# Weight streaming into the raw ring: later loads issued from the ScalarE queue inside the grid-cell loop

A Trainium2 kernel in raw Bass, reviewed for correctness before it was run.

## The reference

~~~python
import numpy as np
import jax
import jax.numpy as jnp
def _softmax(x, axis=-1):
    return jax.nn.softmax(x, axis=axis)
def _gelu(x):
    return jax.nn.gelu(x, approximate=True)
def _silu(x):
    return jax.nn.silu(x)
def _sigmoid(x):
    return jax.nn.sigmoid(x)
def _layernorm(x, axis=-1, eps=1e-05):
    m = jnp.mean(x, axis=axis, keepdims=True)
    v = jnp.var(x, axis=axis, keepdims=True)
    return (x - m) / jnp.sqrt(v + eps)
def _scatter_add(tgt, idx, src, axis=0):
    return tgt.at[idx].add(src)
def _segment_sum(src, seg, n):
    return jax.ops.segment_sum(src, seg, n)
kernel_name = 'mk_conv_preact_d4_conv_nchw16_r4_534e66'
def setup_inputs(seed: int=0):
    np.random.seed(seed)
    _w = jnp.asarray
    def _rec_inputs():
        import jax
        import jax.numpy as jnp
        _gk = jax.random.key(seed)
        x = -0.0005207 + 1.001 * jax.random.normal(jax.random.fold_in(_gk, 1), (8, 16, 32, 32), jnp.float32)
        return x
    x = _rec_inputs()
    def _L0_conv_setup():
        import jax, jax.numpy as jnp
        import numpy as np
        from jax import lax
        NUM_COLS = 4
        NUM_ROWS = 4
        C = 16
        K = 3
        B, H, Wd = (8, 32, 32)
        W_SCALE = 0.05
        def _cell(w, bias, ins):
            if len(ins) < 3:
                pad_shape = (ins[0].shape[0], (3 - len(ins)) * C) + ins[0].shape[2:]
                ins = ins + [jnp.zeros(pad_shape, dtype=ins[0].dtype)]
            x = jnp.concatenate(ins, axis=1)
            y = lax.conv_general_dilated(x, w, window_strides=(1, 1), padding='SAME', dimension_numbers=('NCHW', 'OIHW', 'NCHW'))
            y = jax.nn.relu(y + bias[None, :, None, None])
            right, up, down = jnp.split(y, 3, axis=1)
            return (right, up, down)
        key = jax.random.key(seed)
        k1, k2 = jax.random.split(key, 2)
        x = jax.random.normal(k1, (B, C, H, Wd), dtype=jnp.float32)
        W = jax.random.normal(k2, (NUM_COLS, NUM_ROWS, 3 * C, 3 * C, K, K), dtype=jnp.float32) * W_SCALE
        b = jnp.zeros((NUM_COLS, NUM_ROWS, 3 * C), dtype=jnp.float32)
        return {'input_tensor': x, 'W': W, 'b': b}
    _L0_conv_all = _L0_conv_setup()
    _L0_conv_in = {k: v for k, v in _L0_conv_all.items() if k in ('W', 'b')}
    del _L0_conv_all
    def _L1_conv_setup():
        import jax, jax.numpy as jnp
        import numpy as np
        KERNEL_SIZE = 3
        STRIDE = 1
        PADDING = 1
        key = jax.random.key(seed)
        k1, k2 = jax.random.split(key)
        x = jax.random.normal(k1, (16, 16, 128, 128), dtype=jnp.float32)
        K = jax.random.normal(k2, (3, 3, 16, 16), dtype=jnp.float32)
        return {'x': x, 'K': K}
    _L1_conv_all = _L1_conv_setup()
    _L1_conv_in = {k: v for k, v in _L1_conv_all.items() if k in ('K',)}
    del _L1_conv_all
    def _L2_conv_setup():
        import jax, jax.numpy as jnp
        import numpy as np
        key = jax.random.key(seed)
        uvs = jax.random.normal(key, (16, 16, 128, 64), dtype=jnp.float32)
        return {'uvs': uvs}
    _L2_conv_all = _L2_conv_setup()
    _L2_conv_in = {k: v for k, v in _L2_conv_all.items() if k in ()}
    del _L2_conv_all
    def _L3_conv_setup():
        import jax, jax.numpy as jnp
        import numpy as np
        from jax import lax
        NUM_COLS = 4
        NUM_ROWS = 4
        C = 16
        K = 3
        B, H, Wd = (8, 32, 32)
        W_SCALE = 0.05
        def _cell(w, bias, ins):
            if len(ins) < 3:
                pad_shape = (ins[0].shape[0], (3 - len(ins)) * C) + ins[0].shape[2:]
                ins = ins + [jnp.zeros(pad_shape, dtype=ins[0].dtype)]
            x = jnp.concatenate(ins, axis=1)
            y = lax.conv_general_dilated(x, w, window_strides=(1, 1), padding='SAME', dimension_numbers=('NCHW', 'OIHW', 'NCHW'))
            y = jax.nn.relu(y + bias[None, :, None, None])
            right, up, down = jnp.split(y, 3, axis=1)
            return (right, up, down)
        key = jax.random.key(seed)
        k1, k2 = jax.random.split(key, 2)
        x = jax.random.normal(k1, (B, C, H, Wd), dtype=jnp.float32)
        W = jax.random.normal(k2, (NUM_COLS, NUM_ROWS, 3 * C, 3 * C, K, K), dtype=jnp.float32) * W_SCALE
        b = jnp.zeros((NUM_COLS, NUM_ROWS, 3 * C), dtype=jnp.float32)
        return {'input_tensor': x, 'W': W, 'b': b}
    _L3_conv_all = _L3_conv_setup()
    _L3_conv_in = {k: v for k, v in _L3_conv_all.items() if k in ('W', 'b')}
    del _L3_conv_all
    return {'x': x, 'L0_conv_W': _L0_conv_in['W'], 'L0_conv_b': _L0_conv_in['b'], 'L1_conv_K': _L1_conv_in['K'], 'L3_conv_W': _L3_conv_in['W'], 'L3_conv_b': _L3_conv_in['b']}
def reference(x, L0_conv_W, L0_conv_b, L1_conv_K, L3_conv_W, L3_conv_b):
    import jax
    import jax.numpy as jnp
    def _L0_conv_ref(input_tensor, W, b):
        import jax, jax.numpy as jnp
        import numpy as np
        from jax import lax
        NUM_COLS = 4
        NUM_ROWS = 4
        C = 16
        K = 3
        B, H, Wd = (8, 32, 32)
        W_SCALE = 0.05
        def _cell(w, bias, ins):
            if len(ins) < 3:
                pad_shape = (ins[0].shape[0], (3 - len(ins)) * C) + ins[0].shape[2:]
                ins = ins + [jnp.zeros(pad_shape, dtype=ins[0].dtype)]
            x = jnp.concatenate(ins, axis=1)
            y = lax.conv_general_dilated(x, w, window_strides=(1, 1), padding='SAME', dimension_numbers=('NCHW', 'OIHW', 'NCHW'))
            y = jax.nn.relu(y + bias[None, :, None, None])
            right, up, down = jnp.split(y, 3, axis=1)
            return (right, up, down)
        outs = [None] * NUM_ROWS
        for col in range(NUM_COLS):
            for row in range(NUM_ROWS):
                if col == 0:
                    ins = [input_tensor] if row == 0 else [outs[row - 1][-1]]
                elif row == 0:
                    ins = [outs[row][0], outs[row + 1][1]]
                elif row == NUM_ROWS - 1:
                    ins = [outs[row][0], outs[row - 1][-1]]
                else:
                    ins = [outs[row][0], outs[row + 1][1], outs[row - 1][-1]]
                outs[row] = _cell(W[col, row], b[col, row], ins)
        return outs[-1][0]
    def _L1_conv_ref(x, K):
        import jax, jax.numpy as jnp
        import numpy as np
        KERNEL_SIZE = 3
        STRIDE = 1
        PADDING = 1
        k = KERNEL_SIZE
        C = x.shape[1]
        O = K.shape[-1]
        Kw = K.reshape(k * k * C, O).reshape(C, k, k, O)
        Kw = jnp.transpose(Kw, (1, 2, 0, 3))
        y = jax.lax.conv_general_dilated(x, Kw, window_strides=(STRIDE, STRIDE), padding=[(PADDING, PADDING), (PADDING, PADDING)], dimension_numbers=('NCHW', 'HWIO', 'NCHW'))
        P = x.shape[-1] + 2 * PADDING
        n_loop = len(range(0, P - k, STRIDE))
        out_size = (P - k) // STRIDE + 1
        idx = jnp.arange(out_size)
        m = (idx < n_loop).astype(y.dtype)
        y = y * m[:, None] * m[None, :]
        return y
    def _L2_conv_ref(uvs):
        import jax, jax.numpy as jnp
        import numpy as np
        u, v = jnp.split(uvs, 2, axis=1)
        left_gate = jax.nn.relu(jnp.sign(jnp.einsum('bkmd,bkd->bkm', u, v.sum(axis=2))))[..., None]
        right_gate = jax.nn.relu(jnp.sign(jnp.einsum('bknd,bkd->bkn', v, u.sum(axis=2))))[..., None]
        return jnp.concatenate([left_gate * u, right_gate * v], axis=1)
    def _L3_conv_ref(input_tensor, W, b):
        import jax, jax.numpy as jnp
        import numpy as np
        from jax import lax
        NUM_COLS = 4
        NUM_ROWS = 4
        C = 16
        K = 3
        B, H, Wd = (8, 32, 32)
        W_SCALE = 0.05
        def _cell(w, bias, ins):
            if len(ins) < 3:
                pad_shape = (ins[0].shape[0], (3 - len(ins)) * C) + ins[0].shape[2:]
                ins = ins + [jnp.zeros(pad_shape, dtype=ins[0].dtype)]
            x = jnp.concatenate(ins, axis=1)
            y = lax.conv_general_dilated(x, w, window_strides=(1, 1), padding='SAME', dimension_numbers=('NCHW', 'OIHW', 'NCHW'))
            y = jax.nn.relu(y + bias[None, :, None, None])
            right, up, down = jnp.split(y, 3, axis=1)
            return (right, up, down)
        outs = [None] * NUM_ROWS
        for col in range(NUM_COLS):
            for row in range(NUM_ROWS):
                if col == 0:
                    ins = [input_tensor] if row == 0 else [outs[row - 1][-1]]
                elif row == 0:
                    ins = [outs[row][0], outs[row + 1][1]]
                elif row == NUM_ROWS - 1:
                    ins = [outs[row][0], outs[row - 1][-1]]
                else:
                    ins = [outs[row][0], outs[row + 1][1], outs[row - 1][-1]]
                outs[row] = _cell(W[col, row], b[col, row], ins)
        return outs[-1][0]
    def _gn(v, G=8, eps=1e-05):
        B_, C_, H_, W_ = v.shape
        g = v.reshape(B_, G, C_ // G, H_, W_)
        m = jnp.mean(g, axis=(2, 3, 4), keepdims=True)
        s = jnp.var(g, axis=(2, 3, 4), keepdims=True)
        return ((g - m) / jnp.sqrt(s + eps)).reshape(v.shape)
    def _ln_c(v, eps=1e-06):
        m = jnp.mean(v, axis=1, keepdims=True)
        s = jnp.var(v, axis=1, keepdims=True)
        return (v - m) / jnp.sqrt(s + eps)
    def _ln_t(v, eps=1e-05):
        m = jnp.mean(v, axis=-1, keepdims=True)
        s = jnp.var(v, axis=-1, keepdims=True)
        return (v - m) / jnp.sqrt(s + eps)
    def _to_tokens(v):
        B_, C_, H_, W_ = v.shape
        return v.reshape(B_, C_, H_ * W_).transpose(0, 2, 1)
    def _from_tokens(t, like):
        B_, C_, H_, W_ = like.shape
        return t.transpose(0, 2, 1).reshape(B_, C_, H_, W_)
    x = x + _L0_conv_ref(_gn(x), L0_conv_W, L0_conv_b)
    x = x + _L1_conv_ref(_gn(x), L1_conv_K)
    x = x + _L2_conv_ref(_gn(x))
    x = x + _L3_conv_ref(_gn(x), L3_conv_W, L3_conv_b)
    return x
_drawn_inputs = setup_inputs
def setup_inputs(seed=0):
    import zlib
    import numpy as np
    out = dict(_drawn_inputs(seed))
    spreads = {'L0_conv_b': (0.0, 0.1), 'L3_conv_b': (0.0, 0.1)}
    factors = {}
    for name, (base, spread) in spreads.items():
        noise = np.random.default_rng([zlib.crc32(name.encode()), seed]).standard_normal(out[name].shape)
        drawn = base * np.exp(spread * noise) if base else spread * noise
        out[name] = jnp.asarray(drawn.astype(out[name].dtype))
    for name, factor in factors.items():
        out[name] = (out[name] * factor).astype(out[name].dtype)
    return out
~~~

## The kernel before

This version passed the check below.

Parts that the change does not touch are left out, as marked.

~~~python
from contextlib import ExitStack
import numpy as np
import concourse.bass as bass
from concourse import mybir
F32 = mybir.dt.float32
F16 = mybir.dt.float16
ALU = mybir.AluOpType
ACT = mybir.ActivationFunctionType
AX = mybir.AxisListType
COLS, ROWS = 4, 4
N_GRID = COLS * ROWS
C = 16
RIGHT, UP, DOWN = range(3)
IMAGES, SIDE = 8, 32
HALVES = 2
NI = IMAGES // HALVES
PAIRS = SIDE // 2
PITCH = SIDE + 2
STORED = PAIRS + 1
PIX = PAIRS * SIDE
Q = 2 * C
TAPS = 6
NINE = 9
W_SCALE = 256.0
GN_EPS = 1e-05
BANKS = 8
T_RING = 4
RAW_RING = 3
COPIED_COLS = (COLS - 1,)
COPIED_BY = ("dve", "dve", "dve", "act")
HIGH_ON_ACT = [(1, 1), (1, 2), (2, 1), (2, 2), (3, 0), (3, 2)]
NOT_PACKED = [(3, 1), (3, 2)]
AFTER = {(0, 0): [2], (0, 1): [3], (1, 0): [4], (1, 1): [5], (2, 1): [6], (3, 1): [7], (4, 1): [8], (5, 1): [16],
# ... lines 34 to 37 left out
BUSY_N = 256
ENTRY_BUSY = {0: 8}
CELL_BUSY = {(32, 1): 10}
ORDER = sorted(((c, r) for c in range(COLS) for r in range(ROWS)), key=lambda cr: (2 * cr[0] + cr[1], cr[0]))
# ... lines 42 to 45 left out
def streams_out(c, r):
    if c == COLS - 1:
        return [RIGHT] if r == ROWS - 1 else [DOWN]
    outs = [RIGHT] + [UP] * (r > 0) + [DOWN] * (r < ROWS - 1)
    return outs[1:] + outs[:1] if len(outs) == 3 else outs
def copied(c, r):
    return [DOWN] if c in COPIED_COLS and DOWN in streams_out(c, r) else []
def target(c, r, stream):
    return {RIGHT: (c + 1, r), UP: (c + 1, r - 1), DOWN: (c, r + 1)}[stream]
IN_PLACE, TWO_PACKED, THREE, THREE_PACKED = range(4)
def scheme(c, r):
    plain = (c, r) in NOT_PACKED
    return {1: IN_PLACE, 2: TWO_PACKED, 3: THREE if plain else THREE_PACKED}[len(streams_in(c, r))]
def places(c, r, stream):
    ins = streams_in(c, r)
    i = ins.index(stream)
    return [(0, i, 0), (1, i, 1)]
def products(how):
    def taps(rows, plane, first):
        return [(rows, plane, tap % 2, tap // 2, first + tap) for tap in range(TAPS)]
    if how == IN_PLACE:
        return [(Q, plane, off, dx, first + 3 * off + dx) for plane, first in ((0, 0), (0, NINE), (1, 0))
# ... lines 68 to 73 left out
WEIGHTS = {
# ... lines 75 to 80 left out
BLOCKS = 2 * TAPS + 2
RAW_WIDTH = BLOCKS * 3 * Q
SIZES = {"first": 2 * NINE * 4 * Q, "heavy": BLOCKS * 3 * Q, "light": 4 * TAPS * Q // 2}
SLOTS = {"first": 4, "heavy": 3, "light": 4}
PARTS = {1: [(0, 1, 4)], 2: [(0, 2, 2)], 3: [(0, 2, 2), (2, 1, 4)]}
PACK_AHEAD = 2
CONV = (-1, -1)
SETS = [("L0", c, r) for c, r in ORDER] + [("L1",) + CONV] + [("L3", c, r) for c, r in ORDER]
def set_shape(s):
    if s[0] == "L1":
        return 1, 1
    return len(streams_in(*s[1:])), len(streams_out(*s[1:]))
def width_of(s):
    return 4 * Q if scheme_of(s) == IN_PLACE else set_shape(s)[1] * Q
def scheme_of(s):
    return IN_PLACE if s[0] == "L1" else scheme(*s[1:])
def jobs_in(c, r):
    if c <= 0:
        return [(0, 4, 1, k) for k in range(NI if c == 0 else 1)]
    return [(first, count, tiles, k) for first, count, tiles in PARTS[len(streams_out(c, r))] for k in range(NI // tiles)]
def images_in(c, r, k):
    if c == 0:
# ... lines 103 to 105 left out
def lanes_of(c, r, stream):
# ... lines 107 to 109 left out
    slot = 0
    for first, count, tiles in PARTS[len(outs)]:
        each = NI // tiles
        if first <= outs.index(stream) < first + count:
            return [(t * each, each, 128 // tiles * t + Q * (outs.index(stream) - first), slot) for t in range(tiles)]
        slot += each
def item_of(r, stream):
    return items(r).index(stream)
def items(r):
    return sorted(streams_out(0, r), reverse=True)
def size_of(s):
    return {IN_PLACE: "first", THREE_PACKED: "heavy"}.get(scheme_of(s), "light")
def program_order():
    def grid(first):
# ... lines 124 to 129 left out
def jobs_of(st):
    return len(jobs_in(*SETS[st[1]][1:])) if st[0] == "cell" else 1
def build(nc, x, weights, biases, consts, out):
    with ExitStack() as ctx:
        def sb(name, shape, dt):
            return ctx.enter_context(nc.sbuf_tensor(name, shape, dt))
        def sem(name):
            return ctx.enter_context(nc.semaphore(name))
# ... lines 138 to 146 left out
        act_out = sb("act_out", [128, T_RING, PIX], F32)
        raw = sb("raw", [128, RAW_RING, RAW_WIDTH], F32)
        w16 = {size: [sb(f"w16_{size}{n}", [128, SIZES[size]], F16) for n in range(SLOTS[size])] for size in SIZES}
        shifts = {(b, r): sb(f"shifts{b}{r}", [3 * Q, NI, STORED, PITCH], F16)
# ... lines 151 to 166 left out
        bank = [ctx.enter_context(nc.psum_tensor(f"bank{i}", [128, PIX], F32)) for i in range(BANKS)]
        x_loaded = [sem(f"x_loaded{b}") for b in range(HALVES)]
        consts_loaded = sem("consts_loaded")
        biases_loaded = sem("biases_loaded")
        raw_loaded = [sem(f"raw_loaded{i}") for i in range(RAW_RING)]
        raw_high = sem("raw_high")
        weights_ready = sem("weights_ready")
        zeroed = sem("zeroed")
        pads_zeroed = sem("pads_zeroed")
# ... lines 176 to 200 left out
        order = [(st, k) for st in program for k in range(jobs_of(st))]
        jobs = {st: [j for j, (o, _) in enumerate(order) if o == st] for st in program}
        emptied, counts = {}, {signal.name: 0 for signal in (act_bank_read, *dve_bank_read)}
        for st in program:
# ... lines 205 to 209 left out
        entries = [(feeds[n], b) for n in feeds for b in range(HALVES)]
        halves = {b: [st for st in program if st[0] == "cell" and st[2] == b] for b in range(HALVES)}
        def arrival(b, r, s):
            return pool_moved[b, r] if s == RIGHT else moved[b, r, s]
        def moves(st, queue="sp"):
            _, i, b = st
            _, c, r = SETS[i]
            source = cell_out[b][cell_no[st] % 2].rearrange("p i e a x -> p i e (a x)")
            found = []
            for s in sorted(streams_out(c, r), key=[DOWN, UP, RIGHT].index):
                tc, tr = target(c, r, s)
                if tc == COLS or tc == 0 or (queue == "pool") != (s == RIGHT):
                    continue
                goal = inp[b][tr].rearrange("p i e a x -> p i e (a x)")
                for n, (part, quad, plane) in enumerate(places(tc, tr, s)):
                    for t, (image, each, lane, slot) in enumerate(lanes_of(c, r, s)):
                        if s in copied(c, r) and COPIED_BY[t] != "sp":
                            continue
                        for par in range(2):
# ... lines 229 to 237 left out
        def copies(st, engine):
# ... lines 239 to 242 left out
            for s in copied(c, r):
                tc, tr = target(c, r, s)
                quad = places(tc, tr, s)[0][1]
                for t, (image, each, p, slot) in enumerate(lanes_of(c, r, s)):
                    if COPIED_BY[t] != engine:
                        continue
# ... lines 249 to 251 left out
            return found
        copiers = {"dve": (dve_shift_done, dve_moved), "act": (act_shift_done, act_moved)}
        cell_no = {st: n for b in range(HALVES) for n, st in enumerate(halves[b])}
        cells = [st for st in program if st[0] == "cell"]
        packing = [st for st in cells if scheme(*SETS[st[1]][1:]) in (TWO_PACKED, THREE_PACKED)]
        packed_at = {}
        for st in packing:
            n, (_, c, r) = cells.index(st), SETS[st[1]]
            def newest(streams):
                sources = [{RIGHT: (c - 1, r), UP: (c - 1, r + 1), DOWN: (c, r - 1)}[s] for s in streams]
                return max(m for m, o in enumerate(cells[:n])
                           if o[2] == st[2] and SETS[o[1]][1:] in sources)
            ins = streams_in(c, r)
            if len(ins) == 3:
                m = newest(ins[:2])
                at = cells[min(n - 1, max(n - PACK_AHEAD, m + 2))]
                packed_at.setdefault((at, len(jobs[at]) + 1 if m == n - 1 else 0), []).append(("early", st))
                ins = ins[2:]
            m = newest(ins)
            at = cells[n - (PACK_AHEAD if m <= n - 2 * HALVES else 1)]
            soon = DOWN in ins and DOWN in copied(c, r - 1)
            bank_no = len(jobs[at]) + 1 if m == n - 1 else 0 if soon else 1
            packed_at.setdefault((at, bank_no), []).append(("late", st))
        places_of = sorted(packed_at, key=lambda a: (program.index(a[0]), a[1]))
        late = [st for place in places_of for which, st in packed_at[place] if which == "late"]
        early = [st for place in places_of for which, st in packed_at[place] if which == "early"]
        pack_no = {}
        for n, st in enumerate(late):
            pack_no[st] = (pack_no[late[n - 1]] if n else 0) + (2 if len(streams_in(*SETS[st[1]][1:])) == 2 else 1)
        early_no = {st: n + 1 for n, st in enumerate(early)}
        shift_no = {st: 16 * 3 * (1 + len([o for o in early[:n] if o[2] == st[2]])) for n, st in enumerate(early)}
        shift_after = {cells[cells.index(next(o for o in halves[st[2]] if SETS[o[1]] ==
                                              (SETS[st[1]][0], SETS[st[1]][1] - 1, SETS[st[1]][2]))) + 1]: st for st in early}
        copying = [st for st in cells if copied(*SETS[st[1]][1:])]
        copied_before = {st: n for n, st in enumerate(copying)}
        totals = {}
        arrivals, left, copied_from = {}, {}, {}
        for st in cells:
            _, i, b = st
            _, c, r = SETS[i]
            if (c, r) != (0, 0):
                for s in streams_in(c, r) if c else []:
                    arrivals[st, s] = []
                    if r and s in copied(c, r - 1) and s == DOWN:
                        if moved[b, r, s].name in totals:
                            arrivals[st, s].append((moved[b, r, s], totals[moved[b, r, s].name]))
                        above = next(o for o in halves[b] if SETS[o[1]] == (SETS[i][0], c, r - 1))
                        copied_from[st, s] = above
                        arrivals[st, s] += [(done, copied_before[above] + 1) for _, done in copiers.values()]
                    else:
                        signal = arrival(b, r, s)
                        arrivals[st, s].append((signal, totals[signal.name]))
            for s in streams_out(c, r):
                tc, tr = target(c, r, s)
                signal = arrival(b, tr, s) if tc < COLS else None
                n = len([m for m in moves(st) + moves(st, "pool") if m[1] is signal])
                if n:
                    totals[signal.name] = totals.get(signal.name, 0) + 16 * n
                    left.setdefault(st, []).append((signal, totals[signal.name]))
            if st in copied_before:
                left.setdefault(st, []).extend((done, copied_before[st] + 1) for _, done in copiers.values())
        high_no = {}
        for st in cells:
            if SETS[st[1]][1:] not in HIGH_ON_ACT + [(COLS - 1, ROWS - 1)]:
                for j in jobs[st]:
                    high_no[j] = len(high_no) + 1
        def written(st):
            return emptied[jobs[st][-1]][1]
        splits = [0, 1] + [i for at in AFTER for i in AFTER[at]]
        split_no = {i: n + 1 for n, i in enumerate(splits)}
        home, user, slot_of = {}, {}, {}
        for i in splits:
            size = size_of(SETS[i])
            n = len([o for o in home if size_of(SETS[o]) == size])
            home[i] = w16[size][n % SLOTS[size]]
            user[i] = slot_of.get((size, n % SLOTS[size]))
            slot_of[size, n % SLOTS[size]] = i
        block = ctx.enter_context(nc.Block())
        @block.sync
        def _(sp):
            def load_weights(p):
                i = splits[p]
                rows, blocks, _ = WEIGHTS[scheme_of(SETS[i])]
                width = blocks * width_of(SETS[i])
                if p >= RAW_RING:
                    sp.wait_ge(weights_ready, p - RAW_RING + 1)
                sp.dma_start(raw[0:rows, p % RAW_RING, 0:width], weights[i, 0:rows, 0:width]).then_inc(
                    raw_loaded[p % RAW_RING], 16)
            sp.dma_start(res[:, 0, :], x[0]).then_inc(x_loaded[0], 16)
            sp.dma_start(res[:, 1, :], x[1]).then_inc(x_loaded[1], 16)
            sp.dma_start(bias[:, :], biases).then_inc(biases_loaded, 16)
            for b in range(HALVES):
                sp.wait_ge(x_loaded[b], 16)
            for p in range(1, RAW_RING):
                load_weights(p)
            ahead = RAW_RING
            for at, st in enumerate(cells):
                while at and ahead < len(splits) and split_no[splits[ahead - RAW_RING]] <= 2 + len(
                        [i for o in cells[:at] for i in AFTER.get(o[1:], [])]):
                    load_weights(ahead)
                    ahead += 1
                bank_no = -1
                for k, signal, source, to in moves(st):
                    if k > bank_no:
                        sp.wait_ge(cell_written, emptied[jobs[st][k]][1])
                    bank_no = k
                    sp.dma_start(to, source).then_inc(signal, 16)
                if bank_no < len(jobs[st]) - 1:
                    sp.wait_ge(cell_written, written(st))
            for b in range(HALVES):
                sp.dma_start(out[b], res[:, b, :]).then_inc(stored, 16)
            sp.wait_ge(stored, 16 * HALVES)
        @block.gpsimd
        def _(pool):
            pool.memset(eps4[:, :], 0.25 * GN_EPS)
            pool.memset(zeros[:, :], 0.0).then_inc(zeros_ready, 1)
            for b in range(HALVES):
                last = pool.memset(normed_rows[b][:, :, :], 0.0)
            last.then_inc(zeroed, 1)
            for k in range(2):
                for b in range(HALVES):
                    pool.memset(cell_rows[b][k][:, :, 0:PITCH:PITCH - 1], 0.0)
                    last = pool.memset(cell_rows[b][k][:, 0:1 + NI * 2 * STORED:STORED, 1:1 + SIDE], 0.0)
            last.then_inc(zeroed, 1)
            def move_shifts(st):
                _, i, b = st
                r = SETS[i][2]
                for signal, count in arrivals[st, RIGHT]:
                    pool.wait_ge(signal, count)
                source = inp[b][r][0:Q, :, 0].rearrange("p i a x -> p i (a x)")
                for dx in range(3):
                    to = shifts[b, r][Q * dx:Q * dx + Q].rearrange("p i a x -> p i (a x)")
                    n = STORED * PITCH - dx
                    pool.dma_start(to[:, :, 0:n], source[:, :, dx:dx + n]).then_inc(shifts_moved[b], 16)
            for st in cells:
                if st in shift_after:
                    move_shifts(shift_after[st])
                last_k = -1
                for k, signal, source, to in moves(st, "pool"):
                    if k > last_k:
                        pool.wait_ge(cell_written, emptied[jobs[st][k]][1])
                    last_k = k
                    pool.dma_start(to, source).then_inc(signal, 16)
        @block.tensor
        def _(pe):
            def conv(st, k):
# ... lines 398 to 401 left out
                r = SETS[i][2]
                steps = products(scheme_of(SETS[i]))
                j = jobs[st][k]
                for n, (rows, plane, off, dx, block_no) in enumerate(steps):
                    if k == 0 and n == 0 and scheme_of(SETS[i]) == TWO_PACKED:
                        pe.wait_ge(packed, pack_no[st] - 1)
                    if k == 0 and st in pack_no and plane == 1 and steps[n - 1][1] != 1:
                        pe.wait_ge(packed, pack_no[st])
                    for t, image in enumerate(images_in(*SETS[i][1:], k)):
                        p, w = 128 // tiles * t, (block_no * n_out + first) * Q
                        source = shifts[b, r][0:rows, image] if plane == 2 else inp[b][r][0:rows, image, plane]
                        last = pe.matmul(bank[j % BANKS][p:p + m, :],
                                         home[i][0:rows, w:w + m],
                                         source[:, off:off + PAIRS, dx:dx + SIDE],
                                         start=n == 0, stop=n == len(steps) - 1)
                last.then_inc(sums_ready, 1)
            emitted = {}
            def conv_in_place(st, end=3 * NINE):
# ... lines 420 to 424 left out
                tiles = [slice(0, 128)] if SETS[i] == ("L1",) + CONV else [slice(Q * t, Q * t + Q) for t in range(NI)]
                begin = emitted.get(st, 0)
                emitted[st] = end
                if begin == 0:
                    for j in jobs[st]:
                        if j >= BANKS:
                            pe.wait_ge(*emptied[j - BANKS])
                    if st[0] == "cell" and entered:
                        keep_busy(jobs[st][0], ENTRY_BUSY.get(i, 0) if b == 0 else 0)
                    pe.wait_ge(raw_high, split_no[i])
                for n, (_, plane, off, dx, block_no) in list(enumerate(steps))[begin:end]:
                    if n == NINE:
                        pe.wait_ge(weights_ready, split_no[i])
                    for t, lanes in enumerate(tiles):
                        if entered:
                            rows = 1 + plane * STORED
                            if t == 0 and n == 0:
                                pe.wait_ge(high_split, entries.index((i, b)) + 1)
                            if t == 0 and plane == 1 and steps[n - 1][1] == 0:
                                pe.wait_ge(low_split, entries.index((i, b)) + 1)
                            source = normed_rows[b]
                        else:
                            rows = 1 + (2 * t + plane) * STORED
                            if n == 0:
                                pe.wait_ge(high_done, high_no[jobs[above][t]])
                            if plane == 1 and steps[n - 1][1] == 0:
                                pe.wait_ge(cell_written, emptied[jobs[above][t]][1])
                            source = cell_rows[b][cell_no[above] % 2]
                        first = rows + off - 1
                        last = pe.matmul(bank[jobs[st][t] % BANKS][:, :],
                                         home[i][lanes, block_no * 4 * Q:block_no * 4 * Q + 4 * Q],
                                         source[lanes, first:first + PAIRS, dx:dx + SIDE],
                                         start=n == 0, stop=n == len(steps) - 1)
                        if n == len(steps) - 1:
                            last.then_inc(sums_ready, 1)
            def keep_busy(j, n):
# ... lines 461 to 482 left out
            def grid_cell(st):
                _, i, b = st
                if scheme_of(SETS[i]) == IN_PLACE:
                    conv_in_place(st)
                    return
                for k, j in enumerate(jobs[st]):
                    pe.wait_ge(*emptied[j - BANKS])
                    if k == 0:
                        keep_busy(j, CELL_BUSY.get((i, b), 0))
                        pe.wait_ge(pads_zeroed, 1)
                        pe.wait_ge(weights_ready, split_no[i])
                        for s in streams_in(*SETS[i][1:]):
                            for signal, count in arrivals[st, s]:
# ... lines 496 to 508 left out
            group_mean(0, 1)
            conv_in_place(cells[0], 14)
            group_var(0, 1)
            conv_in_place(cells[0])
            for st in cells[1:2 * N_GRID - 1]:
                grid_cell(st)
            conv0, conv1 = [("conv", N_GRID, b) for b in range(HALVES)]
            root0, root1 = cells[2 * N_GRID:2 * N_GRID + 2]
            busy_before(("mean", 1, 0), 10)
            group_mean(1, 0)
            busy_before(("var", 1, 0), 3)
            group_var(1, 0)
            grid_cell(cells[2 * N_GRID - 1])
            conv_in_place(conv0, 12)
            group_mean(1, 1)
# ... lines 524 to 548 left out
            busy_before(root1, 8)
            for st in cells[2 * N_GRID + 1:]:
                grid_cell(st)
        def copier(eng, copy, name):
# ... lines 553 to 567 left out
        def _(act):
            shift, even_rows = copier(act, act.copy, "act")
            def weights_high(i):
                rows, blocks, _ = WEIGHTS[scheme_of(SETS[i])]
                width = blocks * width_of(SETS[i])
                p = split_no[i] - 1
                act.wait_ge(raw_loaded[p % RAW_RING], 16 * (p // RAW_RING + 1))
                if user[i] is not None:
                    kind = "conv" if SETS[user[i]][0] == "L1" else "cell"
                    act.wait_ge(sums_ready, jobs[kind, user[i], HALVES - 1][-1] + 1)
                act.activation(home[i][0:rows, 0:width], raw[0:rows, p % RAW_RING, 0:width], ACT.Copy,
                               scale=W_SCALE).then_inc(raw_high, 1)
            def zero_pads(b, r):
                pad = zeros[:, 0:2 * PITCH].rearrange("p (e x) -> p e x", e=2).unsqueeze(1).broadcast_to([128, NI, 2, PITCH])
                for plane in range(2):
                    last = act.copy(inp[b][r][:, :, plane, 0:STORED:PAIRS, :], pad)
                if (b, r) in shifts:
                    last = act.copy(shifts[b, r][:, :, 0:STORED:PAIRS, :], pad[0:3 * Q])
                return last
            def square_root(n, b):
                j = jobs["var", n, b][0]
                act.wait_ge(sums_ready, j + 1)
                act.activation(root[:, b:b + 1], bank[j % BANKS][:, 0:1], ACT.Sqrt, bias=eps4[:, 0:1],
                               scale=0.25).then_inc(root_ready[b], 1)
            def high_part(n, b):
                act.wait_ge(centre_ready[b], 1 if n == 1 else 2)
                act.activation(normed16[b][:, 0, 0:PAIRS, 1:1 + SIDE], res[:, b, :].rearrange("p (a x) -> p a x", a=PAIRS),
                               ACT.Identity, bias=centre[:, b:b + 1], scale=scale[:, b:b + 1]).then_inc(high_split, 1)
            def evacuate(st):
                _, i, b = st
                _, c, r = SETS[i]
                col = 4 * ((0 if i < N_GRID else N_GRID) + c * ROWS + r)
                part = [k if c == 0 else int(first > 0) for k, (first, _, _, _) in enumerate(jobs_in(c, r))]
                high_too = (c, r) in HIGH_ON_ACT
                if high_too:
                    for signal, count in left.get(halves[b][cell_no[st] - 2], []):
                        act.wait_ge(signal, count)
                for k, j in enumerate(jobs[st]):
                    act.wait_ge(sums_ready, j + 1)
                    if high_too:
                        act.activation(cell_out[b][cell_no[st] % 2][:, k, 0, 0:PAIRS, 1:1 + SIDE],
                                       bank[j % BANKS][:, :].rearrange("p (a x) -> p a x", a=PAIRS), ACT.Relu,
                                       bias=bias[:, col + part[k]:col + part[k] + 1], scale=1.0 / W_SCALE)
                    n = emptied[j][1] - 1
                    if n >= T_RING:
                        act.wait_ge(cell_written, n - T_RING + 1)
                    act.activation(act_out[:, n % T_RING, :], bank[j % BANKS][:, :], ACT.Relu,
                                   bias=bias[:, col + part[k]:col + part[k] + 1], scale=1.0 / W_SCALE).then_inc(act_bank_read, 1)
                shift(st, k)
                even_rows(st, k)
            def grid_cell(st):
                evacuate(st)
                for i in AFTER.get(st[1:], []):
                    weights_high(i)
            act.dma_start(const[:, :], consts).then_inc(consts_loaded, 16)
            rows, blocks, _ = WEIGHTS[scheme_of(SETS[0])]
            act.dma_start(raw[0:rows, 0, 0:blocks * width_of(SETS[0])],
                          weights[0, 0:rows, 0:blocks * width_of(SETS[0])]).then_inc(raw_loaded[0], 16)
            act.wait_ge(zeros_ready, 1)
            act.activation(warm[:, :], zeros[:, 0:1], ACT.Sqrt)
            for r in range(2):
                zero_pads(0, r)
            weights_high(0)
            square_root(0, 0)
            for r in range(2, ROWS):
                zero_pads(0, r)
            for r in range(ROWS):
                last = zero_pads(1, r)
            last.then_inc(pads_zeroed, 1)
            square_root(0, 1)
            weights_high(1)
            act.wait_ge(biases_loaded, 16)
            for st in cells[:2 * N_GRID - 1]:
                grid_cell(st)
            square_root(1, 0)
            high_part(1, 0)
            grid_cell(cells[2 * N_GRID - 1])
            square_root(1, 1)
            high_part(1, 1)
            square_root(2, 0)
            square_root(3, 0)
            high_part(3, 0)
            square_root(2, 1)
            evacuate(cells[2 * N_GRID])
            square_root(3, 1)
            high_part(3, 1)
            for i in AFTER[cells[2 * N_GRID][1:]]:
                weights_high(i)
            for st in cells[2 * N_GRID + 1:]:
                grid_cell(st)
        @block.vector
        def _(dve):
            done = [0]
            def step(ins):
                done[0] += 1
                ins.then_inc(dve_step, 1)
                dve.wait_ge(dve_step, done[0])
            def weights_low(i):
                _, blocks, lows = WEIGHTS[scheme_of(SETS[i])]
                m = width_of(SETS[i])
                size = SIZES[size_of(SETS[i])]
                f, w = (v.rearrange("p (k m) -> p k m", m=m) for v in (raw[:, (split_no[i] - 1) % RAW_RING, 0:blocks * m],
                                                                       home[i][:, 0:size // m * m]))
                dve.wait_ge(raw_high, split_no[i])
                for lanes, loaded, to in lows:
                    last = dve.scalar_tensor_tensor(w[lanes, to], f[lanes, loaded], W_SCALE, w[lanes, loaded],
                                                    ALU.mult, ALU.subtract)
                last.then_inc(weights_ready, 1)
            def stats(n, b):
                if n == 0:
# ... lines 678 to 706 left out
            def low_part(n, b):
                e = entries.index((feeds[n], b)) + 1
                t = normed[:, b, :].rearrange("p (a x) -> p a x", a=PAIRS)
                dve.wait_ge(high_split, e)
# ... lines 711 to 742 left out
            def gates(b):
# ... lines 744 to 752 left out
                step(dve.tensor_tensor(res[:, b, :], res[:, b, :], prod[:, b, :], ALU.add))
            def pack(at, bank_no, planes=(0, 1)):
                for which, st in packed_at.get((at, bank_no), []):
                    _, i, b = st
                    r = SETS[i][2]
                    to = inp[b][r]
                    ins = streams_in(*SETS[i][1:])
                    waits = ins[1:2] if which == "early" else ins[-1:] if len(ins) == 3 else ins
                    for s in waits:
                        for signal, count in arrivals[st, s]:
                            dve.wait_ge(signal, count)
                    if which == "early":
                        dve.tensor_copy(to[3 * Q:4 * Q, :, 0], to[Q:2 * Q, :, 0]).then_inc(packed_early, 1)
                    elif len(ins) == 3:
                        dve.tensor_copy(to[3 * Q:4 * Q, :, 1], to[2 * Q:3 * Q, :, 0]).then_inc(packed, 1)
                    else:
# ... lines 769 to 771 left out
            def cell(st):
# ... lines 773 to 775 left out
                if n >= 2:
                    for signal, count in left.get(halves[b][n - 2], []):
                        dve.wait_ge(signal, count)
                if n < 2:
                    dve.wait_ge(zeroed, 2)
                    dve.wait_ge(pads_zeroed, 1)
                for k, j in enumerate(jobs[st]):
                    if st != cells[2 * N_GRID - 2]:
                        pack(st, k)
                    m = emptied[j][1] - 1
# ... lines 786 to 804 left out
                shift(st, k)
                pack(st, len(jobs[st]))
                even_rows(st, k)
                pack(st, len(jobs[st]) + 1)
            highs = [0]
            shift, even_rows = copier(dve, dve.tensor_copy, "dve")
            def grid_cell(st):
                cell(st)
                for i in AFTER.get(st[1:], []):
                    weights_low(i)
            stats(0, 0)
# ... lines 816 to 824 left out
            weights_low(1)
            for st in cells[:2 * N_GRID - 1]:
                grid_cell(st)
            stats(1, 0)
            group_mean(1, 0)
            pack(cells[2 * N_GRID - 2], 0, [0])
            group_var(1, 0)
            pack(cells[2 * N_GRID - 2], 0, [1])
            group_scale(1, 0)
            group_centre(0)
            step(normalise(0))
            low_part(1, 0)
            grid_cell(cells[2 * N_GRID - 1])
            stats(1, 1)
            group_mean(1, 1)
# ... lines 840 to 873 left out
            low_part(3, 1)
            for st in cells[2 * N_GRID:]:
                grid_cell(st)
    return nc
# ... lines 878 to 883 left out
def in_place_set(w, outs):
    v = np.zeros((NI, 2, C, 3, 3, NI, 2, C), w.dtype)
    for t in range(NI):
        for n, o in enumerate(outs):
            part = w[o * C:o * C + C]
            for off in range(3):
# ... lines 890 to 895 left out
def weight_set(w, outs, how):
    n_in = w.shape[1] // C
    v = np.zeros((n_in, 2, C, 3, 2, len(outs), 2, C), w.dtype)
    for g, o in enumerate(outs):
        part = w[o * C:o * C + C].reshape(C, n_in, C, 3, 3)
        for off in range(2):
            for p_in in range(2):
                for p_out in range(2):
                    ky = 2 * off - p_in - p_out + 1
                    if 0 <= ky < 3:
                        v[:, p_in, :, :, off, g, p_out, :] = part[:, :, :, ky, :].transpose(1, 2, 3, 0)
    m = len(outs) * Q
    v = v.reshape(n_in * Q, TAPS * m)
    if how == THREE_PACKED:
# ... lines 910 to 918 left out
def kernel(x, L0_conv_W, L0_conv_b, L1_conv_K, L3_conv_W, L3_conv_b):
# ... lines 920 to 922 left out
    grids = {"L0": (np.asarray(L0_conv_W), np.asarray(L0_conv_b)), "L3": (np.asarray(L3_conv_W), np.asarray(L3_conv_b))}
    weights = np.zeros((len(SETS), 128, RAW_WIDTH), np.float32)
    biases = np.zeros((128, 8 * N_GRID), np.float32)
    for i, (layer, c, r) in enumerate(SETS):
# ... lines 927 to 930 left out
        else:
            outs = streams_out(c, r)
            w = grids[layer][0][c, r][:, :n_in * C]
            lanes = np.stack([grids[layer][1][c, r].reshape(3, C)[o] for o in outs])
            at = 4 * ((0 if layer == "L0" else N_GRID) + c * ROWS + r)
            if c == 0:
                outs = items(r)
                lanes = np.stack([grids[layer][1][c, r].reshape(3, C)[o] for o in outs] + [np.zeros(C, np.float32)] * (4 - n_out))
                for t in range(NI):
                    biases[:, at + t] = np.repeat(np.roll(lanes, t, axis=0)[:, None], 2, axis=1).reshape(-1)
            for n, (first, count, tiles) in enumerate(PARTS[n_out] if c else []):
                biases[:, at + n] = np.tile(np.repeat(lanes[first:first + count, None], 2, axis=1).reshape(-1), tiles)
        how = scheme_of(SETS[i])
        v = in_place_set(w, outs) if how == IN_PLACE else weight_set(w, outs, how)
        weights[i, :v.shape[0], :v.shape[1]] = v
    lane = np.arange(128)
    image, parity, channel = lane // Q, lane // C % 2, lane % C
# ... lines 948 to 953 left out
    consts[:, 256] = np.where(parity == 0, 1.0 / W_SCALE, 0.0)
    arrays = {"x_in": to_lanes(x), "weights_in": weights, "biases_in": biases, "consts_in": consts}
    nc = bacc.Bacc("TRN2", target_bir_lowering=False, num_devices=1)
    args = [nc.dram_tensor(n, a.shape, F32, kind="ExternalInput").ap() for n, a in arrays.items()]
    out = nc.dram_tensor("x_out", (HALVES, 128, PIX), F32, kind="ExternalOutput").ap()
# ... lines 959 to 962 left out
~~~

## The change

The raw fp32 weight sets pass through a three-slot ring. The first three loads stay where they were, and each later load now goes out from the ScalarE DMA queue at the end of a grid cell instead of from SP. A wait for a free ring slot then no longer holds up SP's moves. A slot is refilled under the same `weights_ready` count and the same look-ahead rule as before.

~~~diff
--- before.py
+++ after.py
@@ -332,10 +332,8 @@
             def load_weights(p):
                 i = splits[p]
                 rows, blocks, _ = WEIGHTS[scheme_of(SETS[i])]
                 width = blocks * width_of(SETS[i])
-                if p >= RAW_RING:
-                    sp.wait_ge(weights_ready, p - RAW_RING + 1)
                 sp.dma_start(raw[0:rows, p % RAW_RING, 0:width], weights[i, 0:rows, 0:width]).then_inc(
                     raw_loaded[p % RAW_RING], 16)
             sp.dma_start(res[:, 0, :], x[0]).then_inc(x_loaded[0], 16)
             sp.dma_start(res[:, 1, :], x[1]).then_inc(x_loaded[1], 16)
@@ -343,14 +341,9 @@
             for b in range(HALVES):
                 sp.wait_ge(x_loaded[b], 16)
             for p in range(1, RAW_RING):
                 load_weights(p)
-            ahead = RAW_RING
-            for at, st in enumerate(cells):
-                while at and ahead < len(splits) and split_no[splits[ahead - RAW_RING]] <= 2 + len(
-                        [i for o in cells[:at] for i in AFTER.get(o[1:], [])]):
-                    load_weights(ahead)
-                    ahead += 1
+            for st in cells:
                 bank_no = -1
                 for k, signal, source, to in moves(st):
                     if k > bank_no:
                         sp.wait_ge(cell_written, emptied[jobs[st][k]][1])
@@ -614,12 +607,26 @@
                     act.activation(act_out[:, n % T_RING, :], bank[j % BANKS][:, :], ACT.Relu,
                                    bias=bias[:, col + part[k]:col + part[k] + 1], scale=1.0 / W_SCALE).then_inc(act_bank_read, 1)
                 shift(st, k)
                 even_rows(st, k)
+            def load_weights(st):
+                at = cells.index(st)
+                split = 2 + len([i for o in cells[:at] for i in AFTER.get(o[1:], [])])
+                while loaded[0] < len(splits) and loaded[0] - RAW_RING < split and at:
+                    p = loaded[0]
+                    i = splits[p]
+                    rows, blocks, _ = WEIGHTS[scheme_of(SETS[i])]
+                    width = blocks * width_of(SETS[i])
+                    act.wait_ge(weights_ready, p - RAW_RING + 1)
+                    act.dma_start(raw[0:rows, p % RAW_RING, 0:width], weights[i, 0:rows, 0:width]).then_inc(
+                        raw_loaded[p % RAW_RING], 16)
+                    loaded[0] += 1
+            loaded = [RAW_RING]
             def grid_cell(st):
                 evacuate(st)
                 for i in AFTER.get(st[1:], []):
                     weights_high(i)
+                load_weights(st)
             act.dma_start(const[:, :], consts).then_inc(consts_loaded, 16)
             rows, blocks, _ = WEIGHTS[scheme_of(SETS[0])]
             act.dma_start(raw[0:rows, 0, 0:blocks * width_of(SETS[0])],
                           weights[0, 0:rows, 0:blocks * width_of(SETS[0])]).then_inc(raw_loaded[0], 16)
~~~

## The check

The check is the build for the chip, then a run in the instruction-level simulator with its race detector on. The run must end, and the outputs must be finite and agree with the reference within bounds. The ways it can end:

A. it passes
B. a data race: two accesses to the same memory (SBUF, PSUM or DRAM) that nothing orders, a PSUM bank conflict among them
C. a semaphore race: a wait that different increments can meet, or an increment or clear that is not ordered with a wait and can change what the wait sees
D. deadlock or hang: instructions wait on each other for ever, whether the build finds the cycle, the simulator stops, or the run times out
E. NaN or inf turns up in an output or on the way
F. wrong values: finite, but they differ from the reference by more than the check allows
G. a read of memory that was never written or still holds another tile's data, or an access out of bounds
H. the build refuses the kernel: no space, an operand or instruction that the hardware rules do not allow, or a check of the builder such as low-precision accumulation
I. the chip stops the program with an error

## The review, before the run

**Ring slots of `raw`.** ACT (`weights_high`) and DVE (`weights_low`) read them, and DMA writes them. A refill for split p waits `act.wait_ge(weights_ready, p - RAW_RING + 1)`. The matching `weights_low` itself waited on `raw_high`, so both readers of the old contents are finished. No overwrite race.

**`raw_loaded` counts.** Each slot receives 16 per load, and the reader waits for `16 * (p // RAW_RING + 1)`. Two loads of one slot are never in flight together, because the second needs `weights_ready` from the first. Mixing the SP and ACT queues on one semaphore is therefore harmless.

**Look-ahead condition.** The old test was `split_no[splits[ahead - RAW_RING]] <= 2 + len(...)`, that is, ahead - 2 <= split. The new test `loaded[0] - RAW_RING < split` is the same inequality. Both need `at` to be nonzero.

**Refill wait on ACT.** The awaited `weights_low` comes before cell `at` in DVE's stream. It needs only ACT work already issued, so this wait alone closes no cycle.

**Position of the load in ACT's stream.** This is the place that deserves the least trust. Before, SP ran independently: it loaded at `at` = 1 while ACT waited in `weights_high`. Now the producer and the waiter share one in-order stream. `grid_cell` does `evacuate(st)`, then `weights_high(i)` for `AFTER`, and only then `load_weights(st)`. Every split must therefore be loaded in a strictly earlier cell than the one that consumes it.

The first trips with numbers:
- `splits` begins 0, 1, 2, 3, 4, 5, 6, 7, 8, 16. Splits p = 0, 1, 2 are preloaded, one by ACT and two by SP's `range(1, RAW_RING)`. `loaded` starts at 3.
- `AFTER` is keyed by (set, half). `weights_low` counts `raw_high` in split order, so cells must follow the order of `AFTER`: (0,0) is `cells[0]` and (0,1) is `cells[1]`.
- ACT, `cells[0]`: `weights_high(2)` has p = 2 and waits `raw_loaded[2]` >= 16, which is met. Then `load_weights` has `at` = 0, so `... and at` is false and nothing is loaded.
- ACT, `cells[1]`: `AFTER[(0, 1)]` is [3]. `weights_high(3)` has `split_no` = 4 and p = 3, so it waits `raw_loaded[0]` >= 32.
- `raw_loaded[0]` holds 16, from the set 0 load. The only DMA that brings it to 32 is the p = 3 load, issued by `load_weights(cells[1])` later in the same ACT stream.

ACT waits for a DMA that it would itself issue next. SP no longer has a load for p >= 3, so nothing else can raise the count.

`raw_high` then stays at 3. DVE stops in `weights_low(3)` on `raw_high` >= 4. PE runs out of emptied banks, and SP stops in a `cell_written` wait. The run cannot end.

**Later splits.** Cell 1 would have loaded p = 3, 4 and 5 together (split = 3). Sets 4 and 5 are consumed in cells 2 and 3, so among the visible first entries only p = 3 is late. A second weak place is `cells[2 * N_GRID]`, which calls `evacuate` and `weights_high` directly and skips `load_weights`. Any load due there would slip by one cell; part of `AFTER` is not shown, so that margin cannot be counted.

**Other checks.** Load shapes and dtypes are unchanged fp32 copies of the same width. DMA from the ACT queue is legal and already used for `const`. `loaded` is defined before any call. Numerics, PSUM banks, packing and moves are untouched. Before the stall, the executed instructions are those of the passing version, so no race or bad read should come first.

Chances: A 3, B 1, C 1, D 93, E 0, F 1, G 1, H 0, I 0.
Forecast: D.

## The result

The version deadlocked.

~~~text
DeadlockException: Deadlock detected!
simulate(): machine quiescent with 7 timeline(s) still parked — deadlock:
  core 0 I-1475: parked on SemWait { wait: SyncWait { sync_type: semaphore, id: 113, ant_name: Some("act_bank_read"), wait_mode: sem_ge_imm, wait_value: Some(9), wait_reg: None }, receive_overhead_ns: 12 }
  core 0 I-505: parked on SemWait { wait: SyncWait { sync_type: semaphore, id: 117, ant_name: Some("cell_written"), wait_mode: sem_ge_imm, wait_value: Some(9), wait_reg: None }, receive_overhead_ns: 8 }
  core 0 I-62: parked on SemWait { wait: SyncWait { sync_type: semaphore, id: 117, ant_name: Some("cell_written"), wait_mode: sem_ge_imm, wait_value: Some(9), wait_reg: None }, receive_overhead_ns: 0 }
  core 0 I-6832: parked on SemWait { wait: SyncWait { sync_type: semaphore, id: 104, ant_name: Some("raw_loaded0"), wait_mode: sem_ge_imm, wait_value: Some(32), wait_reg: None }, receive_overhead_ns: 8 }
  core 0 I-6834: parked on DeviceAcquire { device: Engine { engine: Activation, component: WAIT_STAGE }, role: OTHER, parts: DeviceParts { mask: 65535, mode: 0 } }
  core 0 I-7702: parked on SemWait { wait: SyncWait { sync_type: semaphore, id: 107, ant_name: Some("raw_high"), wait_mode: sem_ge_imm, wait_value: Some(4), wait_reg: None }, receive_overhead_ns: 7 }
  core 0 I-7705: parked on DeviceAcquire { device: Engine { engine: DVE, component: WAIT_STAGE }, role: OTHER, parts: DeviceParts { mask: 65535, mode: 0 } }
  Core 0: ACT waits for an instruction of its own.
  Core 0: ACT is stuck at I-6832 (Activation, kernel.py:571): raw_loaded0 (Sem104) is 16 and must be >= 32. ACT I-6834 (DMACopy, kernel.py:620) would add 16, but comes 1 instruction after this wait, on the same engine; 9 more instructions would add to it.
  Core 0: PL is stuck at I-505 (DMACopy, kernel.py:387): cell_written (Sem117) is 8 and must be >= 9. DVE I-7708 (TensorTensor, kernel.py:809) would add 1, but comes 3 instructions after I-7702, where DVE is stuck; 151 more instructions would add to it.
  Core 0: PE is stuck at I-1475 (EventSemaphore, just before kernel.py:447): act_bank_read (Sem113) is 8 and must be >= 9. ACT I-6841 (Activation, kernel.py:607) would add 1, but comes 5 instructions after I-6832, where ACT is stuck; 151 more instructions would add to it.
  Core 0: SP is stuck at I-62 (DMACopy, kernel.py:351): cell_written (Sem117) is 8 and must be >= 9. DVE I-7708 (TensorTensor, kernel.py:809) would add 1, but comes 3 instructions after I-7702, where DVE is stuck; 151 more instructions would add to it.
[cut]
~~~

## The repair

A later version passed the same check. Against the failing version:

~~~diff
--- before.py
+++ after.py
@@ -616,22 +616,22 @@
                     i = splits[p]
                     rows, blocks, _ = WEIGHTS[scheme_of(SETS[i])]
                     width = blocks * width_of(SETS[i])
                     act.wait_ge(weights_ready, p - RAW_RING + 1)
                     act.dma_start(raw[0:rows, p % RAW_RING, 0:width], weights[i, 0:rows, 0:width]).then_inc(
                         raw_loaded[p % RAW_RING], 16)
                     loaded[0] += 1
             loaded = [RAW_RING]
             def grid_cell(st):
+                load_weights(st)
                 evacuate(st)
                 for i in AFTER.get(st[1:], []):
                     weights_high(i)
-                load_weights(st)
             act.dma_start(const[:, :], consts).then_inc(consts_loaded, 16)
             rows, blocks, _ = WEIGHTS[scheme_of(SETS[0])]
             act.dma_start(raw[0:rows, 0, 0:blocks * width_of(SETS[0])],
                           weights[0, 0:rows, 0:blocks * width_of(SETS[0])]).then_inc(raw_loaded[0], 16)
             act.wait_ge(zeros_ready, 1)
             act.activation(warm[:, :], zeros[:, 0:1], ACT.Sqrt)
             for r in range(2):
                 zero_pads(0, r)
             weights_high(0)
~~~

## Which parts matter

Each of these was run through the same check:

- only the part of the repair at lines 625 to 625 (from `evacuate(st)`) of the failing version: passed the check
- only the part of the repair at lines 628 to 628 (from `load_weights(st)`) of the failing version: deadlocked, as before

## Why

**Code order on ACT.** In the failing version `grid_cell` runs `evacuate(st)`, then `weights_high(i)` for each entry of `AFTER`, then `load_weights(st)`. In the trip for `cells[1]`, the waiter is inside `weights_high(3)` and the holder is inside the `load_weights` call below it. Both sit in the one in-order ACT stream, waiter first.

**The counts.** Splits 0, 1 and 2 are loaded up front: one by ACT, two by SP's `for p in range(1, RAW_RING)`. `loaded = [RAW_RING]` starts the rest at p = 3.

- Trip for `cells[0]`: `AFTER[(0, 0)]` is [2]. `weights_high(2)` has p = 2 and needs `raw_loaded[2]` >= 16, which is met. `load_weights` has `at` = 0, so `... and at` is false and it loads nothing.
- Trip for `cells[1]`: `AFTER[(0, 1)]` is [3]. `weights_high(3)` has p = 3, slot 0, and waits `16 * (p // RAW_RING + 1)` = 32 on `raw_loaded[0]`. The semaphore holds 16 from set 0. The p = 3 load is issued only after this wait.

The tool says the same: `raw_loaded0 (Sem104) is 16 and must be >= 32`, and `ACT I-6834 (DMACopy, kernel.py:620) would add 16, but comes 1 instruction after this wait, on the same engine`. Line 571 is the `act.activation` of `weights_high`; line 620 is the `act.dma_start` of `load_weights`. In the passing version this load came from SP, whose stream did not contain that wait.

**The other engines follow from it.** In the code shown, only `weights_high` raises `raw_high`, so it stays at 3, and DVE parks on 4 in `weights_low(3)`. `cells[0]` and `cells[1]` have four jobs each, so `cell_written` and `act_bank_read` both stand at 8. SP and Pool wait for the ninth `cell_written`, PE for the ninth `act_bank_read`. Those belong to the next cell, behind the two stuck engines.

**The repair.** The cure is `load_weights(st)` before `evacuate(st)` at line 625; alone it passed. The p = 3, 4 and 5 loads now go out before `weights_high(3)`. Their waits on `weights_ready` of 1, 2 and 3 are met by the `weights_low` calls for sets 0, 1 and 2. The last is in DVE's trip for `cells[0]` and needs only ACT work already issued. So the order itself is mended, and no check is loosened.

Removing the call at line 628 does not matter. Alone it deadlocked, since then nothing issues any load from p = 3 on. With both calls present, the second finds the same bound already reached and loads nothing.

**Not settled.** Part of `AFTER` is left out. Where each cell takes one set, the end-of-cell position would have been early enough after `cells[1]`; only the skipped trip at `at` = 0 falls short. Dropping `and at` instead might therefore also work (not run).

## On a chip

A hang is possible on a chip as well: every instruction left that could raise `raw_loaded[0]` comes later in the same ACT stream, and the Trainium skill's "TensorE: Matmul & The Clock Gate" calls the ScalarE queue strict FIFO. Nothing was run on a chip, and nothing shown says whether its sequencer could issue the DMA while the earlier activation is still waiting; in the simulator the DMA was held behind it.

## The review in hindsight

The review was right, and named the same wait and the same holder as the tool. The step that decided it was to place producer and waiter in one stream: "Every split must therefore be loaded in a strictly earlier cell than the one that consumes it." It then counted the first two trips and found `raw_loaded[0]` at 16 against 32.

It also foresaw `raw_high` stopping at 3, DVE parked on 4, PE out of emptied banks and SP in a `cell_written` wait. It left out Pool, which parks on the same `cell_written` count.

Its second suspicion was that `cells[2 * N_GRID]` skips `load_weights`, so that any load due there would slip by one cell. It rightly left this open. The repair does not touch that place and the repaired version passed, so with the load at the front of the cell the skipped call does not stop the run.

## What to carry to other kernels

When a DMA issue moves from a free-running queue into the in-order stream of the engine that waits for its data, check that every issue comes before its wait in that stream. The old wait conditions may all still be right while the position is wrong. Count the first trips by hand, above all where a guard such as `and at` skips one, because the preloaded slots can run out there.
